# A change to a kernel

A Trainium2 kernel in raw Bass. Each change is traced through the code before it is run; then its result is given, and at the end why.

## The inputs

From the reference program:

~~~python
kernel_name = 'mk_decoder_preln_d4_seqx_r8_9ecb3f'
~~~

The reference program's inputs, by name, type and shape:

~~~text
x: float32 [32, 128, 128]
ctx_768: float32 [32, 120, 96]
mask_BxS2_bk0: bool [32, 120]
mask_BxS_bf1: bool [32, 128]
mask_BxS2_bf1: bool [32, 120]
L0_attn_in_proj: float32 [128, 64]
L0_attn_out_proj: float32 [64, 128]
L0_attn_frequencies: float32 [64]
L0_attn_decays: float32 [64]
L0_attn_ss_W: float32 [128, 128]
L0_attn_ss_b: float32 [128]
L0_attn_gate_W: float32 [128, 128]
L0_attn_gate_b: float32 [128]
L0_attn_fin_W: float32 [128, 128]
L0_attn_fin_b: float32 [128]
L0_xattn_Wq: float32 [128, 128]
L0_xattn_bq: float32 [128]
L0_xattn_Wk: float32 [96, 128]
L0_xattn_bk: float32 [128]
L0_xattn_Wv: float32 [96, 128]
L0_xattn_bv: float32 [128]
L0_xattn_Wo: float32 [128, 128]
L0_xattn_bo: float32 [128]
L0_xattn_ln_gamma: float32 [128]
L0_xattn_ln_beta: float32 [128]
L0_ffn_router_w: float32 [8, 128]
L0_ffn_w_gate: float32 [8, 128, 512]
L0_ffn_w_up: float32 [8, 128, 512]
L0_ffn_w_down: float32 [8, 512, 128]
L1_attn_Wproj: float32 [128, 384]
L1_attn_bproj: float32 [384]
L1_attn_W0: float32 [8, 8]
L1_attn_ln_g: float32 [8]
L1_attn_ln_b: float32 [8]
L1_attn_gn_g: float32 [128]
L1_attn_gn_b: float32 [128]
L1_attn_Wout: float32 [128, 128]
L1_attn_bout: float32 [128]
L1_xattn_ln_x_g: float32 [96]
L1_xattn_ln_x_b: float32 [96]
L1_xattn_ln_l_g: float32 [128]
L1_xattn_ln_l_b: float32 [128]
L1_xattn_qn_g: float32 [64]
L1_xattn_kn_g: float32 [64]
L1_xattn_Wq: float32 [128, 128]
L1_xattn_Wkv: float32 [256, 96]
L1_xattn_Wlkv: float32 [256, 128]
L1_xattn_Wo: float32 [128, 128]
L1_xattn_bo: float32 [128]
L1_ffn_gate_w: float32 [64, 128]
L1_ffn_gate_b: float32 [64]
L1_ffn_w1: float32 [64, 88, 128]
L1_ffn_w2: float32 [64, 128, 88]
L1_ffn_w3: float32 [64, 88, 128]
L1_ffn_ws1: float32 [176, 128]
L1_ffn_ws2: float32 [128, 176]
L1_ffn_ws3: float32 [176, 128]
L2_attn_W_qkv: float32 [384, 128]
L2_attn_W_out: float32 [128, 128]
L2_attn_b_out: float32 [128]
L2_xattn_Wq: float32 [128, 128]
L2_xattn_Wk: float32 [96, 128]
L2_xattn_Wv: float32 [96, 128]
L2_xattn_W_film_in: float32 [128, 256]
L2_xattn_b_film_in: float32 [256]
L2_xattn_W_film_out: float32 [128, 256]
L2_xattn_b_film_out: float32 [256]
L2_xattn_g_norm_in: float32 [128]
L2_xattn_b_norm_in: float32 [128]
L2_xattn_g_norm_out: float32 [128]
L2_xattn_b_norm_out: float32 [128]
L2_xattn_g_ffn: float32 [128]
L2_xattn_b_ffn: float32 [128]
L2_xattn_W1: float32 [128, 512]
L2_xattn_b1: float32 [512]
L2_xattn_W2: float32 [512, 128]
L2_xattn_b2: float32 [128]
L2_xattn_log_dt: float32 [128]
L2_xattn_A_re: float32 [128, 64]
L2_xattn_A_im: float32 [128, 64]
L2_xattn_C_re: float32 [128, 64]
L2_xattn_C_im: float32 [128, 64]
L2_xattn_D_skip: float32 [128]
L2_xattn_mod_gate: float32 []
L2_ffn_router_w: float32 [8, 128]
L2_ffn_actor_w1: float32 [50, 128]
L2_ffn_actor_b1: float32 [50]
L2_ffn_actor_w2: float32 [6, 50]
L2_ffn_actor_b2: float32 [6]
L2_ffn_gate_w: float32 [8, 336, 128]
L2_ffn_up_w: float32 [8, 336, 128]
L2_ffn_down_w: float32 [8, 128, 336]
L3_attn_gamma: float32 [128]
L3_attn_w_qkv: float32 [128, 3072]
L3_attn_w_out: float32 [1024, 128]
L3_xattn_q_w: float32 [128, 128]
L3_xattn_q_b: float32 [128]
L3_xattn_kv_w: float32 [96, 256]
L3_xattn_kv_b: float32 [256]
L3_xattn_proj_w: float32 [128, 128]
L3_xattn_proj_b: float32 [128]
L3_ffn_W_up: float32 [512, 128]
L3_ffn_W_down: float32 [128, 512]
L3_ffn_W_q: float32 [512, 128]
L3_ffn_keys: float32 [4, 64, 2, 64]
L3_ffn_down_embed: float32 [512, 128]
L3_ffn_up_embed: float32 [512, 128]
~~~

## The kernel

This version passes the check below. Parts that the changes do not touch are left out, as marked.

~~~python
from collections import namedtuple
from contextlib import ExitStack, contextmanager
import numpy as np
import concourse.bass as bass
from concourse import mybir
F32 = mybir.dt.float32
BF16 = mybir.dt.bfloat16
I32 = mybir.dt.int32
U8 = mybir.dt.uint8
U32 = mybir.dt.uint32
ALU = mybir.AluOpType
ACT = mybir.ActivationFunctionType
AX = mybir.AxisListType
NB, S, D = 32, 128, 128
SC, DC = 120, 96
P = 128
# ... lines 17 to 40 left out
        def sb(name, shape, dt=F32):
            return ctx.enter_context(nc.sbuf_tensor(f"{label}_{name}", shape, dt))
        def ps(name, shape, dt=F32):
            return ctx.enter_context(nc.psum_tensor(f"{label}_{name}", shape, dt))
# ... lines 45 to 106 left out
PER = 4
def skewed(eng, depth, n=NB, per=PER):
# ... lines 109 to 113 left out
        return lambda lag: [(i * per + (head + k - lag), (k - lag) % per)]
    for t in range(head):
        yield fixed(t)
    with eng.Fori(0, loops) as i:
        for k in range(per):
            yield running(i, k)
    for t in range(head + loops * per, n + depth):
        yield fixed(t)
def halved(eng, depth, n=2 * NB, per=PER):
    head = -(-depth // per) * per
    loops = (n - head) // per
    def fixed(t):
        return lambda lag: [((t - lag) // 2, (t - lag) % 2, t - lag, (t - lag) % per)] if 0 <= t - lag < n else []
    def running(i, k):
        return lambda lag: [(i * (per // 2) + (head + k - lag) // 2, (k - lag) % 2, i * per + (head + k - lag), (k - lag) % per)]
    for t in range(head):
        yield fixed(t)
    with eng.Fori(0, loops) as i:
        for k in range(per):
            yield running(i, k)
    for t in range(head + loops * per, n + depth):
        yield fixed(t)
def written_out(depth, n=NB, per=PER):
    def fixed(t):
        return lambda lag: [(t - lag, (t - lag) % per)] if 0 <= t - lag < n else []
    for t in range(n + depth):
        yield fixed(t)
# ... lines 141 to 146 stand in the diff
        ins.then_inc(self.sem, 1)
        return self.n
    def need(self, n):
        self.eng.wait_ge(self.sem, n)
def turns_removed(dve, chain, arg, n):
    chain(dve.tensor_scalar(n, arg, float(1 / (2 * np.pi)), ROUND, ALU.mult, ALU.add))
    chain(dve.tensor_scalar(n, n, ROUND, None, ALU.subtract))
    for part in TWO_PI:
        chain(dve.scalar_tensor_tensor(out=arg, in0=n, scalar=-part, in1=arg, op0=ALU.mult, op1=ALU.add))
    chain(dve.tensor_scalar(arg, arg, 3.1415925, -3.1415925, ALU.min, ALU.max))
def flip_vector(R, dve, s, T):
    E = T.router.shape[1]
    for i in range(NB // 4 // U):
        for u, b, n in held(i):
            if b == 1:
                norm_rest(R, dve, s)
            for r in range(4):
                last = normalised(R, dve, b * 4 + r, T.xhat[:, u, r])
            last.then_inc(s.xhat_ready, 1)
        for u, b, n in held(i):
            dve.wait_ge(s.logits_psum, n)
            dve.tensor_copy(T.logits[:, bass.ds(b * 4, 4), :], T.p_r[:, u, 0:4 * E].rearrange("p (r e) -> p r e", r=4)).then_inc(s.logits_ready, 1)
def flip_tensor(R, pe, s, T):
    E = T.router.shape[1]
    with pe.Fori(0, NB // 4 // U) as i:
        for u, b, n in held(i):
            pe.wait_ge(s.xhat_ready, n)
# ... lines 174 to 317 left out
def l0_attn(nc, R, A):
    NS, GROUP = 64, 32
    kernel_rows = nc.dram_tensor("kernel_rows", (P, 2 * S), F32, kind="Internal").ap()
    with phase(nc, "l0_attn", SSM + "var_ready rstd_ready shift_ready k_in w_in vchain decay_ready phase_ready trig_ready envelope_ready "
# ... lines 322 to 342 left out
        with nc.Block() as block:
# ... lines 344 to 360 left out
            def _(pool):
                roots_first(R, pool, s)
                roots_rest(R, pool, s)
                pool.wait_ge(s.conv_copied, 4)
                with pool.Fori(0, NB // 2 // U) as i:
                    for u, b, n in held(i):
                        pool.wait_ge(s.xhat_ready, n)
                        pool.tensor_copy(yrow[:, u], pair(y, b)).then_inc(s.y_ready, 1)
# ... lines 369 to 439 left out
            def _(pe):
# ... lines 441 to 446 left out
                with pe.Fori(0, NB // 2 // U) as i:
                    for u, b, n in held(i):
                        pe.wait_ge(s.xhat_ready, n)
                        pe.wait_ge(s.y_ready, n)
                        for k, rows in enumerate((xhat, yrow)):
# ... lines 452 to 472 left out
def l0_xattn(nc, R, A):
    H, HD, SUB = 16, 8, 4
    SCALE = HD ** -0.5
    with phase(nc, "l0_xattn", "var_ready rstd_ready shift_ready w_in ones_set vchain pchain xhat_ready ctx_ready xT_psum xT_ready "
# ... lines 477 to 489 left out
        p_s, p_a, p_c, p_av, p_r = ps("p_s", [P, 4, SUB * P]), ps("p_a", [P, 512]), ps("p_c", [P, 512]), ps("p_av", [P, SUB, P]), ps("p_r", [P, SUB, P])
        with nc.Block() as block:
            @block.sync
            def _(sp):
                load(sp, A, s.w_in, [(wq, "L0_xattn_Wq"), (wo, "L0_xattn_Wo"), (bq, "L0_xattn_bq"), (bo, "L0_xattn_bo"),
                                     (gam, "L0_xattn_ln_gamma"), (bet, "L0_xattn_ln_beta"), (head4, "c_head4")])
                for n, c in (("k", 0), ("v", P)):
                    sp.dma_start(wkv[0:DC, c:c + P], A[f"L0_xattn_W{n}"]).then_inc(s.w_in, DMA)
                    sp.dma_start(wkv[DC:DC + 1, c:c + P], A[f"L0_xattn_b{n}"]).then_inc(s.w_in, DMA)
                sp.wait_ge(s.empty_ready, 2)
                rows = BLOCKS0 // CLEAR0
                for c in range(CLEAR0):
                    sp.dma_start(R.slots0.rearrange("(p a) d -> p a d", p=P)[:, c * rows:(c + 1) * rows], empty[:]).then_inc(s.cleared, DMA)
                sp.wait_ge(s.cleared, CLEAR0 * DMA)
            @block.gpsimd
            def _(pool):
# ... lines 506 to 511 left out
                for t, item in enumerate(skewed(pool, 5)):
# ... lines 513 to 533 left out
            def _(dve):
# ... lines 535 to 541 left out
                for t, item in enumerate(skewed(dve, 5)):
# ... lines 543 to 591 left out
            def _(act):
                act.wait_ge(s.ones_set, 1)
                for item in skewed(act, 5):
# ... lines 595 to 600 left out
                    for b, u in item(3):
                        act.wait_ge(s.powers_ready, b + 1)
                        act.wait_ge(s.scores_psum, b + 1)
                        act.activation(E[0:SC, u % 2, 0:2], p_s[0:SC, 0:2], ACT.Exp, scale=kscale[0:SC, u:u + 1]).then_inc(s.exp_ready, 1)
# ... lines 605 to 612 left out
                    for b, u in item(3):
                        act.activation(E[0:SC, u % 2, 2:4], p_s[0:SC, 2:4], ACT.Exp, scale=kscale[0:SC, u:u + 1]).then_inc(s.exp_ready, 1)
# ... lines 615 to 618 left out
            def _(pe):
                pe.wait_ge(s.w_in, 11 * DMA)
                for item in skewed(pe, 5):
# ... lines 622 to 625 left out
                    for b, u in item(3):
                        pe.wait_ge(s.qT_ready, b + 1)
                        for m in range(SUB):
                            for j in range(4):
                                mm = pe.matmul(p_s[0:SC, j, m * P:(m + 1) * P], kTm[32 * j:32 * j + 32, u, m], qT[32 * j:32 * j + 32, u % 2],
# ... lines 631 to 672 left out
def l0_route(nc, R, A, tab):
    E, REGION = 8, NB * P
    with phase(nc, "l0_route", "var_ready rstd_ready shift_ready w_in vchain xhat_ready xT_psum xT_ready logits_psum top_ready picks_ready "
                   "pair_ready cum_psum cum_taken slot_ready") as (s, sb, ps):
        router, base, first = sb("router", [P, E]), sb("base", [P, E]), sb("first", [P, E])
        lower, lowerb, onesb, dest = sb("lower", [P, P]), sb("lowerb", [P, P], BF16), sb("onesb", [P, P], BF16), sb("dest", [P, NB, 2])
# ... lines 679 to 685 left out
        with nc.Block() as block:
            @block.sync
            def _(sp):
                load(sp, A, s.w_in, [(router, "L0_ffn_router_w"), (lower, "c_before"), (dest, "c_dest2"), (first, "c_first"),
                                     (steps, "c_steps"), (order, "c_order"), (upto, "c_upto")])
            @block.gpsimd
            def _(pool):
                roots_first(R, pool, s)
                roots_rest(R, pool, s)
                last = pool.to_reg(BLOCKS0 * P - 1)
                for b in range(NB):
                    pool.wait_ge(s.slot_ready, b + 1)
                    for k in range(2):
                        pool.indirect_dma_start(R.slots0, bass.IndirectOffsetOnAxis(ap=slot[:, b, k:k + 1], axis=0), x2[:, b % PER, k], None,
                                                bounds_check=last, oob_is_err=False).then_inc(R.sent0[b % PER], DMA)
                for u in range(PER):
                    pool.wait_ge(R.sent0[u], NB // PER * 2 * DMA)
            @block.vector
            def _(dve):
                chain = Steps(dve, s.vchain)
                norm_begin(R, dve, s)
                chain(dve.memset(onesb[:], 1.0))
# ... lines 708 to 711 left out
                for t, item in enumerate(skewed(dve, 6)):
# ... lines 713 to 752 left out
            def _(act):
                act.wait_ge(s.w_in, 7 * DMA)
                for item in skewed(act, 6):
# ... lines 756 to 767 left out
            def _(pe):
                pe.wait_ge(s.w_in, 7 * DMA)
                for item in skewed(pe, 6):
                    for b, u in item(2):
                        pe.wait_ge(s.picks_ready, b + 1)
                        pe.matmul(p_b[:, 0:E], lowerb[:], pb[:, u % 2], start=True, stop=True)
                        pe.matmul(p_b[:, E:2 * E], onesb[:], pb[:, u % 2], start=True, stop=True).then_inc(s.cum_psum, 1)
# ... lines 775 to 783 left out
def l0_experts(nc, R, A, ys, tab):
    E, F, V = 8, 4, 4
    TARGETS = NB * P * 2
    with phase(nc, "l0_experts", "x0 x1 x2 x3 w0 w1 w2 w3 xT_psum+4 xT_ready meta_ready+4 gate_psum up_psum+4 silu_ready h_ready down_in down_psum y_ready") as (s, sb, ps):
# ... lines 788 to 793 left out
        with nc.Block() as block:
            @block.sync
            def _(sp):
                sp.dma_start(down[:], A["L0_ffn_w_down"].rearrange("e p n -> p e n")).then_inc(s.down_in, DMA)
                with sp.Fori(0, TILES0 // V) as i:
                    for u in range(V):
                        j = i * V + u
                        source = sp.value_load(tab[0:1, 0, bass.ds(j, 1)], min_val=0, max_val=E * NB)
                        expert = sp.value_load(tab[0:1, 1, bass.ds(j, 1)], min_val=0, max_val=E - 1)
                        sp.wait_ge(s.xT_psum, j + 1)
                        sp.wait_ge(s.meta_ready, j + 1)
                        sp.dma_start(x[:, u], blocks[bass.ds(source, 1)].rearrange("a p d -> p (a d)")).then_inc(x_in[u], DMA)
                        sp.wait_ge(s.up_psum, j + 1)
                        sp.dma_start(w[:, u], A["L0_ffn_w"][bass.ds(expert, 1)].rearrange("a p n -> p (a n)")).then_inc(w_in[u], DMA)
            @block.gpsimd
            def _(pool):
                last = pool.to_reg(TARGETS - 1)
                for j in range(TILES0):
                    pool.wait_ge(s.y_ready, j + 1)
                    pool.indirect_dma_start(ys, bass.IndirectOffsetOnAxis(ap=to[:, j % V], axis=0), y[:, j % V], None,
                                            bounds_check=last, oob_is_err=False).then_inc(R.stored0[j % V], DMA)
                for v in range(V):
                    pool.wait_ge(R.stored0[v], TILES0 // V * DMA)
            @block.vector
            def _(dve):
                for item in skewed(dve, 6, TILES0):
                    for b, u in item(0):
                        dve.wait_ge(x_in[u], (b - u) * (DMA // V) + DMA)
                        after(dve, R.stored0[u], (b - u) * (DMA // V))
                        dve.tensor_copy(part[:, u], x[:, u, D + 1:D + 2])
                        dve.tensor_copy(to[:, u], x[:, u, D:D + 1]).then_inc(s.meta_ready, 1)
                    for b, u in item(1):
                        dve.wait_ge(s.up_psum, b + (V + 1))
                        dve.wait_ge(s.silu_ready, b + 1)
                        dve.tensor_tensor(h[:, u % 2], sg[:, u % 2], p_u[:, u % 2], ALU.mult).then_inc(s.h_ready, 1)
            @block.scalar
            def _(act):
                act.activation(table[:], R.ones[:, 0:1], ACT.Silu)
                for item in skewed(act, 6, TILES0):
                    for b, u in item(0):
                        act.wait_ge(s.xT_psum, b + (V + 1))
                        act.activation(xT[:, u % 2], p_x[:, 0:P], ACT.Copy).then_inc(s.xT_ready, 1)
                    for b, u in item(1):
                        act.wait_ge(s.gate_psum, b + 1)
                        act.activation(sg[:, u % 2], p_g[:, u % 2], ACT.Silu).then_inc(s.silu_ready, 1)
                    for b, u in item(2):
                        act.wait_ge(s.down_psum, b + 1)
                        act.wait_ge(s.meta_ready, b + (V + 1))
                        act.activation(y[:, u], p_y[:, 0:P], ACT.Copy, scale=part[:, u]).then_inc(s.y_ready, 1)
            @block.tensor
            def _(pe):
                pe.wait_ge(s.down_in, DMA)
                for item in skewed(pe, 6, TILES0):
# ... lines 847 to 865 left out
                                           down[:, bass.ds(expert, 1), f * P:(f + 1) * P].rearrange("p a n -> p (a n)"),
                                           start=(f == 0), stop=(f == F - 1))
                        mm.then_inc(s.down_psum, 1)
def l0_combine(nc, R, A, ys):
    K, V = 2, 4
    with phase(nc, "l0_combine", "vchain got0 got1 got2 got3 got_added") as (s, sb, ps):
        got, total = sb("got", [P, V, G, K * D]), sb("total", [P, G, D])
        got_in = [s.got0, s.got1, s.got2, s.got3]
        rows = ys.rearrange("(b p k) d -> p b (k d)", p=P, k=K)
        with nc.Block() as block:
            @block.sync
            def _(sp):
                for n in range(NG):
                    after(sp, s.got_added, n + 1 - V)
                    sp.dma_start(got[:, n % V], rows[:, n * G:(n + 1) * G]).then_inc(got_in[n % V], DMA)
            @block.vector
            def _(dve):
                chain = Chain(dve, s.vchain)
                for n in range(NG):
                    dve.wait_ge(got_in[n % V], (n // V + 1) * DMA)
                    dve.tensor_tensor(total[:], got[:, n % V, :, 0:D], got[:, n % V, :, D:2 * D], ALU.add).then_inc(s.got_added, 1)
                    dve.wait_ge(s.got_added, n + 1)
                    chain(dve.tensor_tensor(R.x[:, n * G:(n + 1) * G], R.x[:, n * G:(n + 1) * G], total[:], ALU.add))
                    for q in range(G):
                        last = dve.bn_stats(R.bn[:, q], R.x[:, n * G + q])
                    chain(last)
                    for q in range(G):
# ... lines 893 to 898 stand in the diff
        tab = ctx.enter_context(nc.sbuf_tensor("l0_tab", [P, 2, TILES0], U32))
        l0_route(nc, R, A, tab)
        l0_experts(nc, R, A, ys, tab)
        l0_combine(nc, R, A, ys)
PHASES.append(l0_ffn)
def layout_l0_ffn(a):
    spread = lambda v: np.ascontiguousarray(np.broadcast_to(np.asarray(v, np.float32), (P, *np.shape(v))))
    down = a["L0_ffn_w_down"].reshape(8, 4, P, P).transpose(0, 2, 1, 3).reshape(8, P, 512)
    return {
        "L0_ffn_router_w": transposed(a, "L0_ffn_router_w"),
        "L0_ffn_w": np.ascontiguousarray(np.concatenate([a["L0_ffn_w_gate"], a["L0_ffn_w_up"]], 2)), "L0_ffn_w_down": np.ascontiguousarray(down),
        "c_dest2": ((np.arange(NB)[None, :, None] * P + np.arange(P)[:, None, None]) * 2 + np.arange(2)[None, None, :]).astype(np.float32),
        "c_first": spread(np.arange(8) * NB * P), "c_steps": spread(np.arange(NB) * P), "c_order": spread(np.arange(TILES0)),
        "c_upto": spread(np.tril(np.ones((8, 8))))}
LAYOUTS.append(layout_l0_ffn)
def l1_attn(nc, R, A):
    H, HD, SUB = 16, 8, 4
    W = 2 * P
    PAIRS = NB // 2
    with phase(nc, "l1_attn", "var_ready rstd_ready shift_ready w_in blocks_ready composed vchain xhat_ready xT_psum xT_ready kq_psum kq_ready "
                   "proj_psum proj_read scores1_psum keys_ready scores2_psum queries_ready zeros_set sq1_ready var1_ready std1_ready dz1_ready "
                   "step1T_psum step1T_read step1_psum z2_ready sq2_ready var2_ready std2_ready dz2_ready step2T_psum step2T_read step2_psum sums_ready mean_psum centred_ready sq3_ready "
                   "squares_ready sqmean_psum gnvar_ready gnstd_ready ctx_ready ctxT_psum ctxT_ready out_psum out_taken xb_ready") as (s, sb, ps):
        wproj, bproj = sb("wproj", [P, 5 * P]), sb("bproj", [P, 5 * P])
        bparts, bpart, brest, ones3 = sb("bparts", [3, 3 * P], BF16), sb("bpart", [3, 3 * P], BF16), sb("brest", [3, 3 * P]), sb("ones3", [3, P], BF16)
        wT, bqk, bwide = sb("wT", [P, W]), sb("bqk", [P, 2]), sb("bwide", [P, 2, P])
        head4, bhead = sb("head4", [P, SUB]), sb("bhead", [P, 2, SUB])
        wout, bd, bdm, bdc, bout, upper = (sb(n, [P, P]) for n in ("wout", "bd", "bdm", "bdc", "bout", "upper"))
# ... lines 927 to 936 left out
        p_s, p_x, p_y, p_z, p_w = ps("p_s", [P, 4, 512]), ps("p_x", [P, 512]), ps("p_y", [P, 512]), ps("p_z", [P, 512]), ps("p_w", [P, 512])
# ... lines 938 to 949 left out
        scores = p_s[:].rearrange("p j (m t) -> p (j m) t", m=SUB)
        with nc.Block() as block:
            @block.sync
            def _(sp):
                load(sp, A, s.w_in, [(wT, "L1_attn_Wkq_T"), (bqk, "L1_attn_bkq"), (wout, "L1_attn_Wout"), (bd, "L1_attn_W0"),
                                     (bdm, "c_blocks8"), (bout, "L1_attn_bout"), (upper, "c_upper"), (head4, "c_head4"),
                                     (g, "L1_attn_ln_g"), (lnb, "L1_attn_ln_b"), (gng, "L1_attn_gn_g"), (gnb, "L1_attn_gn_b")])
                sp.dma_start(wproj[:, 0:3 * P], A["L1_attn_Wproj"]).then_inc(s.w_in, DMA)
                sp.dma_start(bproj[:, 0:3 * P], A["L1_attn_bproj"]).then_inc(s.w_in, DMA)
            @block.gpsimd
            def _(pool):
                roots_first(R, pool, s)
                roots_rest(R, pool, s)
                pool.wait_ge(s.composed, 2)
                for item in skewed(pool, 4, PAIRS):
                    for b, u in item(3):
                        after(pool, s.out_taken, b)
                        pool.tensor_tensor(side(xb[:]), pair(R.x, b), both(bout), ALU.add).then_inc(s.xb_ready, 1)
            @block.vector
            def _(dve):
# ... lines 970 to 992 left out
                chain(dve.tensor_tensor(bout[:], bout[:], p_z[:, 0:P], ALU.add))
# ... lines 994 to 1025 left out
                for item in skewed(dve, 4, PAIRS):
# ... lines 1027 to 1031 left out
                    for b, u in item(2):
                        dve.wait_ge(s.step1_psum, b + 1)
                        dve.tensor_tensor(z2[:], z[u], p_z[:, 0:W], ALU.subtract).then_inc(s.z2_ready, 1)
# ... lines 1035 to 1079 left out
            def _(act):
                act.wait_ge(s.shift_ready, 1)
                act.wait_ge(s.blocks_ready, 1)
                for item in skewed(act, 4, PAIRS):
# ... lines 1084 to 1116 left out
                            act.activation(proj[:, u, :, r], p_y[:, 0:3 * P].rearrange("p (c n) -> p c n", n=P), ACT.Copy).then_inc(s.proj_read, 1)
                        act.wait_ge(s.proj_read, b * 2 + 2)
                        act.activation(sq1[:], z[u], ACT.Square).then_inc(s.sq1_ready, 1)
                    for b, u in item(1):
                        act.wait_ge(s.step1T_psum, b + 1)
                        act.activation(sT1[:], p_z[:, 0:W], ACT.Copy).then_inc(s.step1T_read, 1)
                    for b, u in item(3):
                        act.wait_ge(s.gnvar_ready, b + 1)
                        act.activation(st3[:, 1], st3[:, 0], ACT.Sqrt).then_inc(s.gnstd_ready, 1)
                    for b, u in item(2):
                        act.wait_ge(s.step2T_psum, b + 1)
                        act.activation(sT2[:], p_w[:, 0:W], ACT.Copy).then_inc(s.step2T_read, 1)
            @block.tensor
            def _(pe):
                def scored(u, r, c):
                    for j in range(4):
                        rows = slice(32 * j, 32 * j + 32)
                        mm = pe.matmul(p_s[:, j], kT[rows, u % 2, r * P:(r + 1) * P], kqTm[rows, u % 2, c, r].rearrange("p m t -> p (m t)"), start=True, stop=True)
                    return mm
                def applied(out, a, dz):
                    for r in range(2):
                        for m in range(SUB):
                            for j in range(4):
                                mm = pe.matmul(out[32 * j:32 * j + 32, r * P:(r + 1) * P], dz[:, 4 * r + j, SUB * m:SUB * (m + 1)].rearrange("p n e -> p (n e)"),
                                               a[:, r, SUB * j + m], start=(m == 0), stop=(m == SUB - 1))
                    return mm
                def rows_of(out, sT):
# ... lines 1144 to 1155 stand in the diff
                        pe.wait_ge(s.xhat_ready, b + 1)
                        for r in range(2):
                            mm = pe.transpose(p_x[:, r * P:(r + 1) * P], xhat[:, r * P:(r + 1) * P], R.ident[:])
                        mm.then_inc(s.xT_psum, 1)
                    for b, u in item(0):
                        pe.wait_ge(s.xT_ready, b + 1)
                        after(pe, s.proj_read, b * 2)
                        pe.matmul(p_y[:, 0:W], wproj[:, P:W], xT[:], start=True, stop=True)
                        pe.matmul(p_y[:, W:2 * W], wproj[:, 0:P], xT[:], start=True, stop=True).then_inc(s.kq_psum, 1)
                    for b, u in item(4):
                        pe.wait_ge(s.ctx_ready, b + 1)
                        for r in range(2):
                            mm = pe.transpose(p_x[:, W + r * P:W + (r + 1) * P], qw[u][:, r * P:(r + 1) * P], R.ident[:])
                        mm.then_inc(s.ctxT_psum, 1)
                    for b, u in item(3):
                        pe.wait_ge(s.sums_ready, b + 1)
                        pe.matmul(p_w[:, W:W + 2 * H], R.ones[:], gs[:, 0], start=True, stop=True).then_inc(s.mean_psum, 1)
                    for b, u in item(1):
                        pe.wait_ge(s.keys_ready, b * 2 + 2)
                        scored(u, 0, 1).then_inc(s.scores2_psum, 1)
                    for b, u in item(4):
                        pe.wait_ge(s.ctxT_ready, b + 1)
                        for r in range(2):
                            mm = pe.matmul(p_x[:, r * P:(r + 1) * P], cT[:, r * P:(r + 1) * P], wout[:], start=True, stop=True)
                        mm.then_inc(s.out_psum, 1)
                    for b, u in item(0):
                        pe.wait_ge(s.kq_ready, b + 1)
                        for r in range(2):
                            if r == 1:
                                pe.wait_ge(s.proj_read, b * 2 + 1)
                            pe.matmul(p_y[:, 0:3 * P], xT[:, r * P:(r + 1) * P], wproj[:, W:5 * P], start=True, stop=False)
                            pe.matmul(p_y[:, 0:3 * P], ones3[:], bparts[:], start=False, stop=True).then_inc(s.proj_psum, 1)
                    for b, u in item(1):
                        pe.wait_ge(s.dz1_ready, b + 1)
                        applied(p_z, keys, dz1[:, u % 2]).then_inc(s.step1T_psum, 1)
# ... lines 1191 to 1196 left out
                    for b, u in item(1):
                        pe.wait_ge(s.step1T_read, b + 1)
                        rows_of(p_z, sT1).then_inc(s.step1_psum, 1)
# ... lines 1200 to 1215 left out
    W, b = a["L1_attn_Wproj"], a["L1_attn_bproj"]
# ... lines 1217 to 1228 left out
def l1_xattn(nc, R, A, xb, ys, xTall):
# ... lines 1230 to 1232 left out
    with phase(nc, "l1_xattn", "var_ready rstd_ready var2_ready rstd2_ready w_in set_ready gammas_ready vchain pchain ctxvar_ready ctxrstd_ready z_ready "
# ... lines 1234 to 1240 left out
        ctxt, m4, mneg, onesb = sb("ctxt", [SC, NB, DC]), sb("m4", [1, NB, SC // 4], U32), sb("mneg", [1, NB, SC], BF16), sb("onesb", [1, P], BF16)
# ... lines 1242 to 1258 left out
        p_s, p_e, p_o = ps("p_s", [P, H, 512]), ps("p_e", [P, 4, P]), ps("p_o", [P, 512])
        with nc.Block() as block:
# ... lines 1261 to 1278 left out
            def _(pool):
# ... lines 1280 to 1286 left out
                for t, item in enumerate(written_out(9)):
# ... lines 1288 to 1318 left out
            def _(dve):
# ... lines 1320 to 1323 left out
                chain(dve.memset(onesb[:], 1.0))
# ... lines 1325 to 1347 left out
                for t, item in enumerate(skewed(dve, 9)):
# ... lines 1349 to 1396 left out
                    for b, u in item(3):
                        dve.wait_ge(s.scores_psum, b + 1)
                        chain(dve.tensor_reduce(nm[:], p_s[:, :, 0:K], AX.X, ALU.max, negate=True))
# ... lines 1400 to 1429 left out
            def _(act):
# ... lines 1431 to 1433 left out
                for item in skewed(act, 9):
# ... lines 1435 to 1448 left out
                    for b, u in item(3):
                        act.wait_ge(s.shift_ready, b + 1)
                        for h in range(H):
                            e = act.activation(E[:, h], p_s[:, h, 0:K], ACT.Exp, bias=nb[:, h:h + 1], scale=rms[:, u, h:h + 1])
# ... lines 1453 to 1480 left out
            def _(pe):
                pe.wait_ge(s.w_in, 16 * DMA)
                pe.wait_ge(s.gammas_ready, 1)
                for t, item in enumerate(skewed(pe, 9)):
# ... lines 1485 to 1506 left out
                    for b, u in item(3):
                        pe.wait_ge(s.qkT_ready, b + 1)
                        for h in range(H):
                            e = slice(h * HD, (h + 1) * HD)
                            pe.matmul(p_s[:, h, 0:K], qT[e], kT[e], start=True, stop=False, skip_group_check=True)
                        for h in range(H):
                            mm = pe.matmul(p_s[:, h, P:K], onesb[:], row(mneg, b), start=False, stop=True, skip_group_check=True)
# ... lines 1514 to 1674 left out
            def _(sp):
                for n in range(NP):
                    after(sp, s.xT_psum, n + 1 - V)
                    after(sp, s.meta_ready, n + 1 - V)
                    sp.dma_start(x[:, n % V], xs[n]).then_inc(x_in[n % V], DMA)
                    after(sp, s.hid_psum, n + 1 - V)
                    sp.dma_start(w13[:, n % V], A["L1_ffn_w13"][n]).then_inc(up_in[n % V], DMA)
                    after(sp, s.y_psum, n + 1 - V)
                    sp.dma_start(w2[:, n % V], A["L1_ffn_w2"][n]).then_inc(down_in[n % V], DMA)
            @block.gpsimd
            def _(pool):
                last = pool.to_reg(TARGETS - 1)
                for n in range(NP):
                    pool.wait_ge(s.y_ready, n + 1)
                    pool.indirect_dma_start(ys, bass.IndirectOffsetOnAxis(ap=to[:, n % V], axis=0), y[:, n % V], None,
                                            bounds_check=last, oob_is_err=False).then_inc(R.stored[n % V], DMA)
                for v in range(V):
                    pool.wait_ge(R.stored[v], NP // V * DMA)
# ... lines 1693 to 1708 left out
            def _(dve):
                for item in written_out(1, NP, V):
                    for n, u in item(1):
                        dve.wait_ge(s.silu_ready, n + 1)
                        after(dve, s.y_psum, n - 1)
                        dve.tensor_tensor(h[:, n % 2], sg[:, n % 2], p_h[0:FP, n % 2, P:2 * P], ALU.mult).then_inc(s.h_ready, 1)
                    for n, u in item(0):
                        dve.wait_ge(x_in[u], (n // V + 1) * DMA)
                        after(dve, R.stored[u], n // V * DMA)
                        dve.tensor_copy(part[:, u], x[:, u, D + 1:D + 2])
                        dve.tensor_copy(to[:, u], x[:, u, D:D + 1]).then_inc(s.meta_ready, 1)
# ... lines 1720 to 1744 left out
def l1_out(nc, R, A, ys, xTall):
    K, V, FC, FP, SPLIT, eps = 6, 4, 2, 88, 3, 1e-6
    PAIRS, W, M = NB // 2, 2 * P, P + 1
    with phase(nc, "l1_out", "w_in got0 got1 got2 got3 vchain pchain gate_psum up_psum silu_ready h_ready got_added down_psum x_added var_ready rstd_ready shift_ready "
# ... lines 1749 to 1761 left out
        with nc.Block() as block:
            @block.sync
            def _(sp):
                for tile, name in ((wg, "L1_ffn_ws1"), (wu, "L1_ffn_ws3"), (wd, "L1_ffn_ws2")):
                    sp.dma_start(tile[:], A[name][0:1].rearrange("a p n -> p (a n)")).then_inc(s.w_in, DMA)
                load(sp, A, s.w_in, [(wqkv, "L2_attn_W_qkv"), (wout, "L2_attn_W_out"), (bout, "L2_attn_b_out")])
                for n in range(PAIRS):
                    after(sp, s.got_added, n + 1 - V)
                    after(sp, s.down_psum, n + 1 - V)
                    sp.dma_start(got[:, n % V].rearrange("p r k d -> p r (k d)"), rows[:, n * 2:n * 2 + 2]).then_inc(got_in[n % V], DMA)
            @block.gpsimd
            def _(pool):
                chain = Chain(pool, s.pchain)
                pool.wait_ge(s.w_in, 6 * DMA)
                for item in written_out(4, PAIRS):
# ... lines 1777 to 1790 left out
            def _(dve):
                chain = Chain(dve, s.vchain)
                for item in written_out(4, PAIRS):
# ... lines 1794 to 1831 left out
            def _(act):
                for item in written_out(4, PAIRS):
# ... lines 1834 to 1857 left out
            def _(pe):
                pe.wait_ge(s.w_in, 6 * DMA)
                for item in written_out(4, PAIRS):
# ... lines 1861 to 1926 left out
        def sb(name, shape):
            return ctx.enter_context(nc.sbuf_tensor(f"xattn_{name}", shape, F32))
# ... lines 1929 to 1934 left out
def l2_film(nc, R, A, toep, xin, film, M):
    H, TOP, HD = 4, 32, 32
    with phase(nc, "l2_film", "toeplitz_in mix_in var_ready rstd_ready shift_ready var2_ready rstd2_ready turned_psum scales_ready w_in vchain set_ready ctx_ready xhat_ready xT_psum xT_ready "
# ... lines 1938 to 1943 left out
        m4, mneg, onesb = sb("m4", [1, NB, SC // 4], U32), sb("mneg", [1, NB, SC], BF16), sb("onesb", [1, P], BF16)
# ... lines 1945 to 1953 left out
        p_s = ps("p_s", [P, H, 512])
        with nc.Block() as block:
            @block.sync
            def _(sp):
                load(sp, A, s.w_in, [(wq, "L2_xattn_Wq"), (wkv, "L2_xattn_Wkv"), (wf, "L2_xattn_W_film"), (bf, "L2_xattn_b_film"),
                                     (gate, "L2_xattn_mod_gate"), (gam, "L2_xattn_g_norm_in"), (bet, "L2_xattn_b_norm_in"),
                                     (m4, "mask_BxS2_bf1"), (tm4, "mask_BxS_bf1"), (turn, "c_turn")])
                sp.dma_start(toep[:], bass.AP(R.ssm_rows.tensor, 0, [[1, P], [2 * S, P], [1, S]])).then_inc(s.toeplitz_in, DMA)
                load(sp, A, s.mix_in, [(M.w1, "L2_xattn_W1"), (M.w2, "L2_xattn_W2"), (M.b1, "L2_xattn_b1"), (M.b2, "L2_xattn_b2"), (M.gf, "L2_xattn_g_ffn"),
                                       (M.bff, "L2_xattn_b_ffn"), (M.go, "L2_xattn_g_norm_out"), (M.bo, "L2_xattn_b_norm_out")])
                sp.wait_ge(s.toeplitz_in, DMA)
                sp.wait_ge(s.mix_in, 8 * DMA)
            @block.gpsimd
            def _(pool):
                roots_first(R, pool, s)
                for t, item in enumerate(skewed(pool, 3)):
                    if t == 1:
                        roots_rest(R, pool, s)
                    for b, u in item(0):
                        after(pool, s.kqv_psum, b - 1)
                        pool.tensor_copy(cT[:, u % 2], row(R.ctxT, b)[0:DC]).then_inc(s.ctx_ready, 1)
                        if t == 1:
                            pool.wait_ge(s.var2_ready, 1)
                            pool.tensor_tensor(rs2[:], v2[:], R.minus_half[:], ALU.pow).then_inc(s.rstd2_ready, 1)
            @block.vector
            def _(dve):
                chain = Steps(dve, s.vchain)
                norm_begin(R, dve, s)
                dve.tensor_copy(onesb[:], R.ones[0:1, :])
# ... lines 1983 to 2029 left out
                for item in skewed(dve, 3):
# ... lines 2031 to 2055 left out
            def _(act):
# ... lines 2057 to 2060 left out
                for t, item in enumerate(skewed(act, 3)):
# ... lines 2062 to 2100 left out
                    for b, u in item(0):
                        act.wait_ge(s.scores_psum, b + 1)
                        act.activation(sc[:, u % 2], p_s[:, :, 0:SC], ACT.Copy).then_inc(s.sc_ready, 1)
# ... lines 2104 to 2107 left out
            def _(pe):
# ... lines 2109 to 2113 left out
                for item in skewed(pe, 3):
# ... lines 2115 to 2124 left out
                    for b, u in item(0):
# ... lines 2126 to 2132 left out
                        for h in range(H):
                            pe.matmul(p_s[:, h, 0:SC], onesb[:], row(mneg, b), start=True, stop=False, skip_group_check=True)
# ... lines 2135 to 2146 left out
                    for b, u in item(0):
                        pe.wait_ge(s.kqv_ready, b + 1)
                        for h in range(H):
                            d = slice(h * HD, (h + 1) * HD)
                            mm = pe.matmul(p_s[:, h, 0:SC], kq[d, SC:SC + P], kq[d, 0:SC], start=False, stop=True, skip_group_check=True)
# ... lines 2152 to 2155 left out
def l2_mix(nc, R, A, toep, xin, film, M):
    GROUP, FC, PAIRS = 32, 4, NB // 2
    with phase(nc, "l2_mix", "vchain rows_psum rows_copied conv_psum conv_copied weights_ready bias_psum bias_ready xhat_ready xt_ready var1_ready rstd1_ready offset_ready h_ready hT_psum hT_ready "
# ... lines 2159 to 2167 left out
        with nc.Block() as block:
            @block.gpsimd
            def _(pool):
                for item in skewed(pool, 3, PAIRS):
                    for b, u in item(0):
                        pool.wait_ge(s.xhat_ready, b + 1)
                        pool.tensor_tensor(pair(R.x, b), pair(R.x, b), both(M.bo), ALU.add).then_inc(s.xb_ready, 1)
                        pool.wait_ge(s.var1_ready, b + 1)
                        pool.tensor_tensor(rs[:, u % 2], rs[:, u % 2], R.minus_half[:, 0:2], ALU.pow).then_inc(s.rstd1_ready, 1)
                    for b, u in item(2):
                        pool.wait_ge(s.var2_ready, b + 1)
                        pool.tensor_tensor(rs2[:, u % 2], rs2[:, u % 2], R.minus_half[:, 0:2], ALU.pow).then_inc(s.rstd2_ready, 1)
            @block.vector
            def _(dve):
# ... lines 2182 to 2198 left out
                for item in skewed(dve, 3, PAIRS):
# ... lines 2200 to 2232 left out
            def _(act):
# ... lines 2234 to 2238 left out
                for item in skewed(act, 3, PAIRS):
# ... lines 2240 to 2256 left out
            def _(pe):
# ... lines 2258 to 2263 left out
                for item in skewed(pe, 3, PAIRS):
# ... lines 2265 to 2299 left out
def l2_ffn(nc, R, A):
    E, AH, LOW, K, I = 8, 50, 64, 6, 336
# ... lines 2302 to 2306 left out
    with phase(nc, "l2_ffn", "var_ready rstd_ready shift_ready vchain w_in xhat_ready xT_psum xT_ready zeroed pre_psum ah_ready al_psum al_ready max_ready exps_ready experts_in shares_ready turned_psum turned_ready rows_out "
# ... lines 2308 to 2321 left out
        with nc.Block() as block:
# ... lines 2323 to 2338 left out
            def _(pool):
                roots_first(R, pool, s)
                roots_rest(R, pool, s)
            @block.vector
            def _(dve):
# ... lines 2344 to 2404 left out
                for item in skewed(dve, 1, NG, 2):
# ... lines 2406 to 2423 left out
            def _(act):
# ... lines 2425 to 2438 left out
                for item in skewed(act, 1, NG, 2):
# ... lines 2440 to 2446 left out
            def _(pe):
# ... lines 2448 to 2479 left out
                for t, item in enumerate(skewed(pe, 1, NG, 2)):
# ... lines 2481 to 2508 left out
def l3_attn(nc, R, A):
    HD, NH, HALF = 64, 16, 8
    HC = HALF * HD // P
    with phase(nc, "l3_attn", "var_ready rstd_ready shift_ready w_in vchain squares_ready rms_ready mask_ready xhat_ready xT_psum xT_ready v_psum v_ready "
# ... lines 2513 to 2520 left out
        p_s, p_e, p_x, p_y = ps("p_s", [P, 2, 2, 512]), ps("p_e", [P, HALF, P]), ps("p_x", [P, 512]), ps("p_y", [P, 512])
        with nc.Block() as block:
            @block.sync
            def _(sp):
                load(sp, A, s.w_in, [(wqkv, "L3_attn_w_qkv"), (wout, "L3_attn_w_out"), (gam, "L3_attn_gamma")])
            @block.gpsimd
            def _(pool):
                roots_first(R, pool, s)
                pool.wait_ge(s.squares_ready, 1)
                pool.tensor_tensor(ssq[:, 0:FIRST], ssq[:, 0:FIRST], R.minus_half[:, 0:FIRST], ALU.pow).then_inc(s.rms_ready, 1)
                roots_rest(R, pool, s)
                pool.wait_ge(s.squares_ready, 2)
                pool.tensor_tensor(ssq[:, FIRST:], ssq[:, FIRST:], R.minus_half[:, FIRST:], ALU.pow).then_inc(s.rms_ready, 1)
            @block.vector
            def _(dve):
# ... lines 2536 to 2552 left out
                for k, item in enumerate(halved(dve, 5)):
# ... lines 2554 to 2564 left out
                    for b, hf, n, u in item(3):
                        dve.wait_ge(s.scores_psum, n + 1)
                        dve.tensor_reduce(nm[:, u % 2], p_s[:, u % 2].rearrange("p a (h t) -> p (a h) t", t=P), AX.X, ALU.max,
# ... lines 2568 to 2593 left out
            def _(act):
                act.wait_ge(s.w_in, 3 * DMA)
                for item in halved(act, 5):
# ... lines 2597 to 2602 left out
                    for odd in range(2):
                        for b, hf, n, u in item(3):
                            act.wait_ge(s.max_ready, n + 1)
                            for c in range(HC):
                                h = odd * HC + c
                                e = act.activation(E[:, u % 2, h], p_s[:, u % 2, odd, c * P:(c + 1) * P], ACT.Exp,
# ... lines 2609 to 2616 left out
            def _(pe):
# ... lines 2618 to 2624 left out
                for item in halved(pe, 5):
# ... lines 2626 to 2639 left out
                    for b, hf, n, u in item(3):
                        pe.wait_ge(s.q_ready, n + 1)
                        pe.wait_ge(s.k_ready, n + 1)
                        for odd in range(2):
                            pe.matmul(p_s[:, u % 2, odd], identb[:], maskb[:].rearrange("p h t -> p (h t)"), start=True, stop=False,
                                      skip_group_check=True)
                        for c in range(HC):
                            for odd in range(2):
                                f = slice(odd * HD, (odd + 1) * HD)
                                mm = pe.matmul(p_s[:, u % 2, odd, c * P:(c + 1) * P], qT[f, u % 2, c], kT[f, u % 2, c], start=False, stop=True,
# ... lines 2650 to 2680 left out
def l3_xattn(nc, R, A):
    H, HD, SUB = 16, 8, 4
    with phase(nc, "l3_xattn", "var_ready rstd_ready shift_ready w_in ones_set vchain xhat_ready ctx_ready xT_psum xT_ready kT_psum kT_ready vq_psum qT_ready va_ready "
# ... lines 2684 to 2693 left out
        p_s, p_a, p_c, p_av, p_r = ps("p_s", [P, 4, SUB * P]), ps("p_a", [P, 512]), ps("p_c", [P, 512]), ps("p_av", [P, SUB, P]), ps("p_r", [P, SUB, P])
        with nc.Block() as block:
            @block.sync
            def _(sp):
                load(sp, A, s.w_in, [(wq, "L3_xattn_q_w"), (wo, "L3_xattn_proj_w"), (bq, "L3_xattn_q_b"), (bo, "L3_xattn_proj_b"),
                                     (head4, "c_head4"), (slot4, "c_slot4")])
                sp.dma_start(wkv[0:DC], A["L3_xattn_kv_w"]).then_inc(s.w_in, DMA)
                sp.dma_start(wkv[DC:DC + 1], A["L3_xattn_kv_b"]).then_inc(s.w_in, DMA)
            @block.gpsimd
            def _(pool):
                roots_first(R, pool, s)
                pool.wait_ge(s.w_in, 8 * DMA)
                for t, item in enumerate(skewed(pool, 4)):
                    if t == 2:
                        roots_rest(R, pool, s)
                    for b, u in item(0):
                        after(pool, s.kT_psum, b - 1)
                        pool.tensor_copy(cT[:, u % 2], row(R.ctxT, b)).then_inc(s.ctx_ready, 1)
                    for b, u in item(3):
                        after(pool, s.out_taken, b - 1)
                        pool.tensor_tensor(xb[:, u % 2], row(R.x, b), bo[:], ALU.add).then_inc(s.xb_ready, 1)
            @block.vector
            def _(dve):
# ... lines 2717 to 2725 left out
                for t, item in enumerate(skewed(dve, 4)):
# ... lines 2727 to 2729 left out
                    for b, u in item(2):
                        dve.wait_ge(s.scores_psum, b + 1)
                        dve.tensor_reduce(nm[:].rearrange("p (j r) -> p j r", j=4)[:, :, 0:SUB],
                                          p_s[:, :, 0:SUB * SC].rearrange("p j (m k) -> p j m k", m=SUB), AX.X, ALU.max, negate=True).then_inc(s.max_ready, 1)
# ... lines 2734 to 2762 left out
            def _(act):
                act.wait_ge(s.w_in, 8 * DMA)
                act.wait_ge(s.ones_set, 1)
                for item in skewed(act, 4):
# ... lines 2767 to 2781 left out
                    for b, u in item(2):
                        act.wait_ge(s.shifted_psum, b + 1)
                        act.activation(E[0:SC], p_s[0:SC], ACT.Exp).then_inc(s.exp_ready, 1)
            @block.tensor
            def _(pe):
                pe.wait_ge(s.w_in, 8 * DMA)
                for item in skewed(pe, 4):
                    for b, u in item(2):
# ... lines 2790 to 2792 left out
                        for j in range(4):
                            rows = slice(32 * j, 32 * j + 32)
                            mm = pe.matmul(p_s[:, j, 0:SUB * SC], qT[rows, u % 2], kTm[rows, u % 2].rearrange("p m k -> p (m k)"), start=True, stop=True)
# ... lines 2796 to 2817 left out
                    for b, u in item(2):
                        pe.wait_ge(s.max_ready, b + 1)
                        pe.transpose(p_c[:, P:256], nm[:], R.ident[:]).then_inc(s.maxT_psum, 1)
                        for m in range(SUB):
                            for j in range(4):
                                rows = slice(32 * j, 32 * j + 32)
                                pe.matmul(p_s[0:SC, j, m * P:(m + 1) * P], kTm[rows, u % 2, m], qT[rows, u % 2], start=(m == 0), stop=False)
                    for b, u in item(2):
                        pe.wait_ge(s.shift_spread, b + 1)
                        for m in range(SUB):
                            for j in range(4):
                                rows = slice(32 * j, 32 * j + 32)
                                mm = pe.matmul(p_s[0:SC, j, m * P:(m + 1) * P], pick[rows, m], nmT[rows], start=False, stop=(m == SUB - 1))
# ... lines 2831 to 2846 left out
def l3_ffn(nc, R, A):
    H, NK, K, NE, HF = 4, 64, 8, 512, 4
    NG_, NC = H * NE, H * 2 * K * K
    W, PAIRS, PER2, PER_W = 2 * P, NB // 2, 2, 4
    with phase(nc, "l3_ffn", "var_ready rstd_ready shift_ready w_in vchain xhat_ready xT_psum xT_ready q_psum q_ready sim_psum sums_ready cut_ready exp_ready "
# ... lines 2852 to 2863 left out
        with nc.Block() as block:
            @block.sync
            def _(sp):
                load(sp, A, s.w_in, [(wq, "L3_ffn_W_q"), (keys, "L3_ffn_keys"), (down, "L3_ffn_down_embed"), (up, "L3_ffn_up_embed"),
                                     (wup, "L3_ffn_W_up"), (wdn, "L3_ffn_W_down")])
            @block.gpsimd
            def _(pool):
                roots_first(R, pool, s)
                roots_rest(R, pool, s)
            @block.vector
            def _(dve):
# ... lines 2875 to 2883 left out
                for item in skewed(dve, 3, PAIRS, PER_W):
# ... lines 2885 to 2935 left out
            def _(act):
# ... lines 2937 to 2951 left out
                for t, item in enumerate(skewed(act, 3, PAIRS, PER_W)):
# ... lines 2953 to 2993 left out
            def _(pe):
# ... lines 2995 to 3016 left out
                for item in skewed(pe, 3, PAIRS, PER_W):
# ... lines 3018 to 3053 left out
                        chosen(b, 0)
                        dense(b, v, 1)
                        chosen(b, 1).then_inc(s.out_psum, 1)
PHASES.append(l3_ffn)
def layout_l3_ffn(a):
    keys = np.zeros((4, 2, 64, 2, 64), np.float32)
    for c in range(4):
        for j in range(2):
            keys[c, j, :, j] = a["L3_ffn_keys"][2 * (c % 2) + j, :, c // 2].T
    chunks = lambda w: np.ascontiguousarray(w.reshape(4, P, P).transpose(1, 0, 2))
    return {
        "L3_ffn_W_q": transposed(a, "L3_ffn_W_q"), "L3_ffn_keys": chunks(keys.reshape(4, P, P)),
        "L3_ffn_down_embed": transposed(a, "L3_ffn_down_embed"), "L3_ffn_up_embed": chunks(a["L3_ffn_up_embed"]),
        "L3_ffn_W_up": transposed(a, "L3_ffn_W_up"), "L3_ffn_W_down": chunks(transposed(a, "L3_ffn_W_down"))}
LAYOUTS.append(layout_l3_ffn)
def decoder(nc, A, out):
    with ExitStack() as ctx:
        def sb(name, shape, dt=F32):
            return ctx.enter_context(nc.sbuf_tensor(name, shape, dt))
        R = Named()
        R.x = sb("x", [P, NB, D])
        R.stats = sb("stats", [P, NB, 2])
        R.vareps = sb("vareps", [P, NB])
        R.rstd = sb("rstd", [P, NB])
        R.shift = sb("shift", [P, NB])
        R.minus_half = sb("minus_half", [P, NB])
        R.bn = sb("bn", [P, 8, 6])
# ... lines 3081 to 3086 stand in the diff
        R.cap = sb("cap", [P, P])
        R.ssm_rows = nc.dram_tensor("ssm_rows", (P, 2 * S), F32, kind="Internal").ap()
        R.share_rows = nc.dram_tensor("share_rows", (8 * NB * P,), F32, kind="Internal").ap()
        R.scattered = [ctx.enter_context(nc.semaphore(f"scattered{u}")) for u in range(PER)]
        R.slots0 = nc.dram_tensor("slots0_in", (BLOCKS0 * P, D + 2), F32, kind="Internal").ap()
        R.sent0 = [ctx.enter_context(nc.semaphore(f"sent0_{u}")) for u in range(4)]
        R.stored0 = [ctx.enter_context(nc.semaphore(f"stored0_{u}")) for u in range(4)]
        R.stored = [ctx.enter_context(nc.semaphore(f"stored{u}")) for u in range(4)]
        with phase(nc, "load", "x_in consts_in fills_done row_done vchain") as (s, _, _):
            with nc.Block() as block:
                @block.sync
                def _(sp):
                    sp.dma_start(R.x[:], A["x"]).then_inc(s.x_in, DMA)
                    sp.dma_start(R.ctxT[0:DC], A["ctx_768"]).then_inc(s.consts_in, DMA)
                    sp.dma_start(R.ident[:], A["c_ident"]).then_inc(s.consts_in, DMA)
                    sp.dma_start(R.causal[:], A["c_causal"]).then_inc(s.consts_in, DMA)
                    sp.dma_start(R.head8[:], A["c_head8"]).then_inc(s.consts_in, DMA)
                    sp.wait_ge(s.consts_in, 4 * DMA)
# ... lines 3105 to 3110 stand in the diff
                    dve.memset(R.ctxT[DC:DC + 1], 1.0)
                    dve.wait_ge(s.x_in, DMA)
                    all_row_stats(R, dve, Chain(dve, s.vchain))
        for p in PHASES:
            p(nc, R, A)
        with phase(nc, "store", "stored") as (s, _, _):
            with nc.Block() as block:
                @block.sync
                def _(sp):
                    sp.dma_start(out, R.x[:]).then_inc(s.stored, DMA)
                    sp.wait_ge(s.stored, DMA)
def constants():
    return {
        "c_ident": np.eye(P, dtype=np.float32),
        "c_causal": np.where(np.arange(P)[None, :] <= np.arange(P)[:, None], 0.0, -3e38).astype(np.float32),
        "c_head8": (np.arange(P)[:, None] // 8 == np.arange(16)[None, :]).astype(np.float32),
    }
def laid_out(a):
    out = {"x": transposed(a, "x", 1, 0, 2), "ctx_768": transposed(a, "ctx_768", 2, 0, 1)}
    for layout in LAYOUTS:
        out.update(layout(a))
    return out
def kernel(**inputs):
    import concourse.bacc as _bacc
    from concourse.bass_utils import run_bass_kernel_spmd as _run
    arrays = laid_out({k: np.asarray(v) for k, v in inputs.items()})
    arrays.update(constants())
# ... lines 3138 to 3144 left out
~~~

## The check

Each version is built for the chip and then run in the instruction-level simulator with its race detector on. The run must end, and the outputs must be finite and agree with the reference within bounds. A version can fail by a data race, a semaphore race, a deadlock, NaN or inf, wrong values, a read of memory that it has not written, or a refusal by the build. The simulator fills memory that was never written with NaN and refuses most reads of bytes that still belong to an earlier tile.

## Change 1, to the kernel above

~~~diff
--- before.py
+++ after.py
@@ -141,6 +141,9 @@
 def after(eng, sem, count):
     if not isinstance(count, int) or count > 0:
         eng.wait_ge(sem, count)
+def kept_warm(R, pe, bank, n):
+    for _ in range(n):
+        pe.matmul(bank, R.onesb[:], R.onesb[:].unsqueeze(1).broadcast_to((P, 2, P)), start=True, stop=True)
 class Steps(Chain):
     def mark(self, ins):
         self.n += 1
@@ -893,6 +896,9 @@
                         last = dve.bn_aggr(R.aggr[:, q], R.bn[:, q])
                     chain(last)
                     dve.tensor_copy(R.stats[:, n * G:(n + 1) * G], R.aggr[:, 0:G])
+            @block.tensor
+            def _(pe):
+                kept_warm(R, pe, ps("p_ones", [P, 2 * P])[:], 100)
 def l0_ffn(nc, R, A):
     ys = nc.dram_tensor("shares0_out", (NB * P * 2, D), F32, kind="Internal").ap()
     with ExitStack() as ctx:
@@ -1144,12 +1150,14 @@
                     for r in range(2):
                         mm = pe.transpose(out[:, r * P:(r + 1) * P], sT[:, r * P:(r + 1) * P], R.ident[:])
                     return mm
+                kept_warm(R, pe, p_z[:, W:2 * W], 45)
                 pe.wait_ge(s.w_in, 14 * DMA)
                 pe.wait_ge(s.blocks_ready, 1)
                 for c, blocks in enumerate((bdc, bd)):
                     pe.matmul(p_w[:, c * P:(c + 1) * P], wT[:, c * P:(c + 1) * P], blocks[:], start=True, stop=True)
                     pe.matmul(p_w[:, W + c * P:W + (c + 1) * P], bwide[:, c], blocks[:], start=True, stop=True)
                 pe.matmul(p_z[:, 0:P], gnb[:], wout[:], start=True, stop=True).then_inc(s.composed, 1)
+                kept_warm(R, pe, p_s[:, 0, 0:W], 20)
                 pe.wait_ge(s.composed, 2)
                 for item in skewed(pe, 4, PAIRS):
                     for b, u in item(0):
@@ -3081,6 +3089,7 @@
         R.aggr = sb("aggr", [P, 8, 2])
         R.ident = sb("ident", [P, P])
         R.ones = sb("ones", [P, P])
+        R.onesb = sb("onesb", [P, P], BF16)
         R.ctxT = sb("ctxT", [DC + 1, NB, SC])
         R.causal = sb("causal", [P, P])
         R.head8 = sb("head8", [P, 16])
@@ -3105,6 +3114,7 @@
                 @block.gpsimd
                 def _(pool):
                     pool.memset(R.ones[:], 1.0)
+                    pool.memset(R.onesb[:], 1.0)
                     pool.memset(R.minus_half[:], -0.5).then_inc(s.fills_done, 1)
                 @block.vector
                 def _(dve):
~~~

### Trace

1. The diff, hunk by hunk.
 - `kept_warm` adds a loop of matmuls into `bank`, with `R.onesb` as stationary operand and a repeated view of it as moving operand.
 - `l0_combine` gains a tensor block: 100 matmuls into a new PSUM tensor `p_ones`, [P, 256] fp32.
 - `l1_attn` on the tensor queue: 45 matmuls into `p_z[:, 256:512]` before the `w_in` wait, and 20 into `p_s[:, 0, 0:256]` between the `composed` increment and the wait for 2.
 - `decoder` adds `R.onesb`, [P, P] BF16, 256 bytes per partition.
 - The load phase adds a GpSimd memset of it. No semaphore is added.

2. Operands of `kept_warm`. Stationary is 128 x 128 bf16. Moving is (P, 2, P) with a step of 0 in the middle dim, so 256 columns; the output is 256 fp32, 1024 bytes, half of a 2 KiB bank. Both operands start at the same partition in SBUF and share a dtype, and the output is fp32 in PSUM. The Trainium skill puts the limit at 512 output columns in one bank, and later dims of an operand are plain element steps, so a zero step is expressible. Does a 2-D output against a 3-D moving operand fail the builder? Element counts agree (2 * 128 = 256); no printed line shows the builder comparing ranks. This stays a small residue.

3. Who writes `R.onesb` before the first read? `pool.memset(R.onesb[:], 1.0)` writes all 128 partitions and 128 columns. GpSimd to SBUF is legal. The increment of `fills_done` rides on the later `minus_half` memset. The first reader is the tensor queue in `l0_combine`, several blocks later. Ordering there rests on block and phase ends; the phase end's code is left out (lines 45 to 106). The printed code relies on that boundary elsewhere: the last `dve.tensor_copy(R.stats...)` of `l0_combine` has no increment at all, and `R.ctxT[DC:DC + 1]` is set with none. The names do not collide: the phase tensors called `onesb` carry a label prefix, and this one is an attribute of `R`.

4. `p_ones` in `l0_combine`. The phase yields `ps`, and no printed line of this phase allocates PSUM, so one bank is added. `l1_attn` takes 4 + 1 + 1 + 1 + 1 = 8 banks, hence no PSUM tensor is held across phases at that point; one bank fits. The loop: trip 0, trip 50 and trip 99 all write the same 256 columns with `start=True, stop=True`. The writes come from one engine, whose matmuls start and complete in program order. Neither the sync queue nor the vector queue touches PSUM here: `got`, `total`, `R.x`, `R.bn` and `R.aggr` are SBUF. Nothing waits on these matmuls, so no count changes. Could the last one still run when `l1_attn` reuses the bank? The next printed writer is the same queue's warm loop; anything else is past the phase boundary.

5. The 45 matmuls into `p_z[:, 256:512]`. They precede `pe.matmul(p_z[:, 0:P], gnb[:], wout[:], ...)` on the same queue. Does another engine read that bank meanwhile? The printed vector read, `bout[:] ... p_z[:, 0:P]`, needs the composing result, which is published by `.then_inc(s.composed, 1)` on that later matmul. So by the increment, all 45 are complete. Do the leftover written bits or values in columns 256 to 511 leak? Later uses write `out[..., r * P:(r + 1) * P]` with r = 0, 1, so columns 0 to 255, and reads are `p_z[:, 0:W]`. In `applied`, each group begins with `start=(m == 0)`, which clears the bank's bits in its quadrant. The warm groups are closed before any of these opens.

6. The 20 matmuls into `p_s[:, 0, 0:256]`. These run while the vector engine may be reading `p_z` and `p_w` after `composed` reaches 1. Is there a bank conflict? `p_s` is [P, 4, 512]: slot 0 is a full 2 KiB bank separate from `p_z` and `p_w`. No printed tensor-queue setup matmul writes `p_s`, so setup code has no result there to read. Vector lines 970 to 1025 are mostly left out; no printed line touches `p_s` there. Afterwards `scored` writes `p_s[:, j]` over all 512 columns with `start=True`, on the same queue, before signalling scores. First, middle and last pairs therefore see no remnant.

7. Waits. `pe.wait_ge(s.composed, 2)` still needs this queue's increment, issued before the 20 matmuls, plus another engine's. The warm loops contain no wait, so they only delay. The `w_in` count of 14 still equals 12 loads plus two `dma_start` calls.

8. Weighing. The riskiest new access is the warm write to the `p_z` bank that the vector engine later reads; the increment on the later `p_z[:, 0:P]` matmul closes it. Residues are the 3-D moving view and the unseen setup lines. No output depends on the new values, so the forecast is a pass.

Verdict before the run: it passes the check (chance of passing: 88 in 100).

### Result

The version passed the check. It also gave the right result on a Trainium2 chip.

## Why change 1 passed

A near version failed with a data race:

~~~text
PsumBankConflict: PSUM bank conflict (core 0): DVE READ(l1_attn_p_z) and the earlier PE WRITE(l1_attn_p_z) both use PSUM bank 6, partitions 0-31, and nothing orders them: the earlier instruction is PE instruction #2899 and engine DVE is only synchronized with PE instructions through #2879.
Prior Instruction I-6706 :  PE Matmult out=[dt.float32@l1_attn_p_z_set+256:[[512, 128], [1, 256]]] in=[dt.bfloat16@onesb_set:[[128, 128], [0, 2], [1, 128]], dt.bfloat16@onesb_set:[[128, 128], [1, 128]]] start_tensor_calc=True stop_tensor_calc=True tile_size=(128, 128) tile_position=(0, 0) 
[cut]
~~~

From that version to this one:

~~~diff
--- before.py
+++ after.py
@@ -1158,9 +1158,7 @@
                     pe.matmul(p_w[:, W + c * P:W + (c + 1) * P], bwide[:, c], blocks[:], start=True, stop=True)
                 pe.matmul(p_z[:, 0:P], gnb[:], wout[:], start=True, stop=True).then_inc(s.composed, 1)
-                kept_warm(R, pe, p_z[:, W:2 * W], 20)
+                kept_warm(R, pe, p_s[:, 0, 0:W], 20)
                 pe.wait_ge(s.composed, 2)
-                for t, item in enumerate(skewed(pe, 4, PAIRS)):
-                    if t == 1:
-                        kept_warm(R, pe, p_z[:, W:2 * W], 20)
+                for item in skewed(pe, 4, PAIRS):
                     for b, u in item(0):
                         pe.wait_ge(s.xhat_ready, b + 1)
~~~

The place most easily broken is the second warm loop, issued right after `pe.matmul(p_z[:, 0:P], gnb[:], wout[:], ...).then_inc(s.composed, 1)`. That increment lets the vector engine read `p_z[:, 0:P]` for `bout`, and it covers no matmul issued after it.

The version keeps this right with `kept_warm(R, pe, p_s[:, 0, 0:W], 20)`: `p_s[:, 0]` is a 2 KiB bank of its own, so the 20 unsignalled matmuls share no bank with that read. The next printed tensor writes of `p_s` are in `scored`, on the same queue.

The near version aimed those matmuls at `p_z[:, W:2 * W]`, there and again at `t == 1`. Its message names a matmul of `onesb` into `l1_attn_p_z` at offset 256, against a DVE read of `l1_attn_p_z`, bank 6, with DVE synchronized through #2879 and the write at #2899: 20 later. That distance fits the 20 matmuls issued straight after the increment, so the read is likely the `bout` one. Columns 256 to 511 and 0 to 127 are disjoint, yet one bank. The rule, from the PSUM skill page and the message, is that engines must be ordered per bank and quadrant, not per address.

The 45 earlier matmuls stay in `p_z` safely, because the increment comes after them on the same in-order queue.

The trace in hindsight. Steps 5 and 6 decided it: the 45 matmuls in `p_z` precede the `composed` increment, and the 20 after it go to a separate bank. Recounted: 256 fp32 columns are 1024 bytes; `l1_attn` takes 4 + 1 + 1 + 1 + 1 = 8 banks; 12 loads plus 2 make 14.

Step 2 left open the 2-D output against the 3-D moving view; the pass settles that the build takes it, and the chip run gave the right result. Step 3 rested on left-out phase-boundary code for `R.onesb`, step 6 on left-out vector setup lines; the run reported no conflict in either.

To carry over. When result-free matmuls are added to keep the tensor engine busy, check each against the increments before it: those issued after an increment must stay off any PSUM bank and quadrant that an engine released by it reads or writes before waiting for a later increment of the tensor engine, even at other columns, unless the tensor queue first waits for that access.
